# A change to a kernel

A Trainium2 kernel in raw Bass. Each change is traced through the code before it is run; then its result is given, and at the end why.

## The inputs

From the reference program:

~~~python
kernel_name = 'mk_gps_d2_gnn_r8_d6e15e'
~~~

The reference program's inputs, by name, type and shape:

~~~text
x: float32 [6250, 256]
src: int32 [200000]
dst: int32 [200000]
edge_type_8: int32 [200000]
L0_gnn_W: float32 [8, 256, 256]
L0_gnn_W_root: float32 [256, 256]
L0_gnn_bias: float32 [256]
L0_mix_Wqkv: float32 [256, 768]
L0_mix_Wproj: float32 [256, 256]
L0_mix_bproj: float32 [256]
L0_mix_ln_g: float32 [256]
L0_mix_ln_b: float32 [256]
L0_mix_Wg1: float32 [256, 64]
L0_mix_bg1: float32 [64]
L0_mix_Wg2: float32 [64, 256]
L0_mix_bg2: float32 [256]
L0_ffn_W_fx: float32 [256, 512]
L0_ffn_b_fx: float32 [512]
L0_ffn_W_x: float32 [256, 512]
L0_ffn_b_x: float32 [512]
L0_ffn_W_slice: float32 [64, 64]
L0_ffn_b_slice: float32 [64]
L0_ffn_W_q: float32 [64, 64]
L0_ffn_W_k: float32 [64, 64]
L0_ffn_W_v: float32 [64, 64]
L0_ffn_W_out: float32 [512, 256]
L0_ffn_b_out: float32 [256]
L0_ffn_temperature: float32 [1, 8, 1, 1]
L1_gnn_w_neigh: float32 [256, 256]
L1_gnn_w_self: float32 [256, 256]
L1_gnn_b_self: float32 [256]
L1_mix_Wqkv: float32 [1536, 256]
L1_mix_Wout: float32 [256, 512]
L1_mix_bout: float32 [256]
L1_ffn_router_w: float32 [8, 256]
L1_ffn_w1: float32 [8, 256, 256]
L1_ffn_b1: float32 [8, 256]
L1_ffn_w2: float32 [8, 256, 256]
L1_ffn_b2: float32 [8, 256]
~~~

## The kernel

This version passes the check below. Parts that the changes do not touch are left out, as marked.

~~~python
import concourse.bass as bass
from concourse import mybir
from contextlib import ExitStack
FP32 = mybir.dt.float32
BF16 = mybir.dt.bfloat16
I32 = mybir.dt.int32
U16 = mybir.dt.uint16
ALU = mybir.AluOpType
ACT = mybir.ActivationFunctionType
AX = mybir.AxisListType.X
P = 128
N = 6250
C = 256
KC = C // P
NT = -(-N // P)
# ... lines 16 to 18 left out
R = 8
ET = -(-E // P)
GRP = 4
G = -(-ET // GRP)
T = G * GRP
BPB = 4
NPR = -(-(G + NT - 1) // BPB) * BPB
NB = NPR // BPB
CPT = -(-NPR // NT)
# ... lines 28 to 32 left out
SEL = P // GRP + NT - 1
# ... lines 34 to 49 left out
SPB = 6
# ... lines 51 to 53 left out
def build(nc, x, src, dst, etype, gnn0_w, gnn0_root, gnn0_bias, mix_wqkv, mix_wq_t, mix_wproj, mix_bproj,
# ... lines 55 to 59 left out
    with ctx:
        sems = {}
        share = {}
        ended = {}
        def take_turns(lane, step, count):
# ... lines 65 to 73 stand in the diff
                "kv_k_mm kv_v_mm kv_sqk kv_sqv kv_v kv_ss kv_v1 kv_pv kv_root kv_inv kv_n1 kv_n2 kv_n3 kv_krs kv_kn "
                "kv_dots_mm kq_mm kq_add",
                "c_x3 c_st c_ag c_var c_rstd c_xn c_x4_t c_x4t c_x34 c_r c_r_mm"):
            for n_, step_ in enumerate(steps.split()):
                take_turns(f"tile_step_{n_}", step_, NT)
# ... lines 79 to 95 left out
        for lane, steps in (
                ("sum_mm", [("g0_sum_mm", NPR), ("g1_sum_mm", NPR)]),
                ("add", [("g0_add", NPR), ("g1_add", NPR)]),
                ("oh", [("g0_oh", NPR + 3), ("g1_oh", NPR + 2)]),
# ... lines 100 to 106 left out
                ("once_3", [("fs_tok_mm", 1), ("d_f_mm", KC)]),
                ("once_4", [("fs_tok", 4), ("w_comb", KC)]),
                ("once_5", [("fs_tokt_mm", 1), ("b_comb", 1)])):
# ... lines 110 to 120 stand in the diff
            for h in range(RS):
                take_turns(f"rows{h}", f"{step_}_rows{h}", 16 * GRP * len(range(h, G, RS)))
        def sem(name):
            name = share.get(name, (name, 0))[0]
            if name not in sems:
                sems[name] = ctx.enter_context(nc.semaphore(name))
            return sems[name]
# ... lines 128 to 133 left out
        y_table = dram("y_table", (NP * R, C))
        y_rows = y_table.rearrange("(n r) c -> n (r c)", r=R)
# ... lines 136 to 145 left out
        typ_t = sb("typ_t", [P, (NPR + 4) * GRP])
        win = sb("win", [1, NPR + 4], I32)
        cnt_at = sb("cnt_at", [1, NT * CPT], I32)
# ... lines 149 to 157 left out
        ident = sb("ident", [P, P])
        identb = sb("identb", [P, P], BF16)
        iota = sb("iota", [P, P])
        ones = sb("ones", [P, P])
# ... lines 162 to 173 left out
        bank = [ctx.enter_context(nc.psum_tensor(f"bank{i}", [P, 512], FP32)) for i in range(8)]
# ... lines 175 to 177 left out
            def take(self, cols, dt=FP32, parts=P):
                words_ = -(-cols // 2) if dt in (BF16, U16) else cols
                a = arena[0:parts, self.at:self.at + words_]
                self.at += words_
                assert self.at <= 30000, self.at
                return a if dt == FP32 else a.bitcast(dt)
        ar = Arena()
# ... lines 185 to 234 left out
        ar = Arena(sort_at)
        x_at = [ar.take(NPR + 4, BF16) for _ in range(TB)]
        x_sel = [ar.take(SEL * GRP).rearrange("p (n j) -> p n j", j=GRP) for _ in range(TB)]
        assert ar.at <= sort_at + 3 * ECOLS
        ar = Arena()
        w_all = ar.take(KC * R * C).rearrange("p (k n) -> p k n", k=KC)
        w_root = ar.take(KC * C).rearrange("p (k n) -> p k n", k=KC)
        w_k0 = ar.take(KC * C).rearrange("p (k n) -> p k n", k=KC)
# ... lines 243 to 246 left out
        lnb = ar.take(KC)
        lnb_b = ar.take(KC * P).rearrange("p (k n) -> p k n", k=KC)
        bg1_b = ar.take(64)
# ... lines 250 to 258 stand in the diff
        stats = [ar.take(6) for _ in range(2)]
        mv = [ar.take(2) for _ in range(2)]
        veps = [ar.take(16) for _ in range(2)]
        rstd = [ar.take(16) for _ in range(2)]
        gstats = [ar.take(6) for _ in range(2)]
        gmean = [ar.take(2) for _ in range(2)]
        xnt = [ar.take(C) for _ in range(2)]
        ysb = [ar.take(R * C) for _ in range(2)]
# ... lines 267 to 273 stand in the diff
        idx_s = ar.take(CH * GRP, I32)
        oh = [ar.take(GRP * P).rearrange("p (j n) -> p j n", j=GRP) for _ in range(4)]
        off_sq = [ar.take(GRP * P).rearrange("p (j n) -> p j n", j=GRP) for _ in range(2)]
        woh = [ar.take(GRP * P).rearrange("p (j n) -> p j n", j=GRP) for _ in range(2)]
        drow = [ar.take(GRP * P, U16) for _ in range(BPB)]
        tohb = [ar.take(GRP * R, BF16).rearrange("p (j n) -> p j n", j=GRP) for _ in range(BPB)]
        oht = [ar.take(GRP * P, BF16) for _ in range(BPB)]
        wsel = [ar.take(GRP * 3 * R).rearrange("p (j k n) -> p j k n", j=GRP, k=3) for _ in range(2)]
        wgt = [ar.take(GRP) for _ in range(2)]
        rc_rest = ar.take(NT * R).rearrange("p (w r) -> p w r", r=R)
        rc_part = ar.take(NT * R).rearrange("p (w r) -> p w r", r=R)
        ar = Arena(0)
# ... lines 286 to 291 left out
        bdc = ar.take(KC * P).rearrange("p (k n) -> p k n", k=KC)
        cden = ar.take(KC)
        assert ar.at <= KC * R * C
# ... lines 295 to 300 stand in the diff
        m_sig = ar.take(C)
        m_pr = ar.take(C)
        m_prt = ar.take(C)
# ... lines 304 to 309 left out
        assert ar.at <= after_norm0
        ar = Arena()
# ... lines 312 to 365 left out
        ar = Arena(after_a)
# ... lines 367 to 370 left out
        ar = Arena()
# ... lines 372 to 406 left out
        ar = Arena(kv_at)
# ... lines 408 to 421 left out
        ar = Arena(after_c)
# ... lines 423 to 429 left out
        ar = Arena(after_norm0)
# ... lines 431 to 439 left out
        ar = Arena(x4_at)
# ... lines 441 to 444 left out
        s_wt = [ar.take(2) for _ in range(SPB)]
        ar = Arena(after_c)
        assert ar.at <= after_norm0
        s_xt = [ar.take(C) for _ in range(3)]
# ... lines 449 to 451 left out
        def upto(step, value):
            return sem(step), value + share.get(step, (step, 0))[1]
        def due(value):
            return not isinstance(value, int) or value > 0
# ... lines 456 to 478 left out
        def is_last(t):
            return isinstance(t, int) and t == NT - 1
        def rows_of(t):
            return LAST if is_last(t) else P
# ... lines 483 to 494 left out
        def at(v, t):
            return v[:, t, :] if isinstance(t, int) else v[:, bass.ds(t, 1), :].rearrange("p a c -> p (a c)")
        def span(v, start, n):
            return v[:, start:start + n] if isinstance(start, int) else v[:, bass.ds(start, n)]
        def windows(eng, first, n, table=win, most=NT - 1):
            _, ws = nc.values_load_multi_w_load_instructions(
                span(table, first, n), engines=[eng.engine], min_val=0, max_val=most,
                skip_runtime_bounds_check_because="a target is below N, so its window is below NT")
            return list(ws)
# ... lines 504 to 698 left out
                sp.wait_ge(*upto("r_tiles", half + 1))
# ... lines 700 to 724 left out
        def _(pool):
# ... lines 726 to 758 left out
            for t, s, n in node_tiles(pool):
                pool.wait_ge(*upto("n0_var", t + 1))
                alone(pool)
                pool.tensor_tensor(rstd[s][:, 0:1], veps[s][:, 0:1], mhalf[:, 0:1], ALU.pow).then_inc(sem("n0_rstd"), 1)
                if not due(t):
                    pool.wait_ge(*upto("w0_in", 16 * 9))
                pool.tensor_copy(at(acc, t), bias0_b).then_inc(sem("n0_init"), 1)
            pool.wait_ge(*upto("n0_gvar", 1))
            pool.tensor_tensor(grstd[:, :], grstd[:, :], mhalf[:, 0:1].broadcast_to([P, NT]), ALU.pow).then_inc(sem("n0_grstd"), 1)
            pool.wait_ge(*upto("n0_grstd", 1))
            pool.wait_ge(*upto("n0_init", NT))
# ... lines 770 to 793 left out
            pool.iota(tok_i, pattern=[[P, NT]], base=0, channel_multiplier=1).then_inc(sem("zero_t"), 1)
# ... lines 795 to 797 left out
            def scatter(t):
                if t % RB == 0:
                    pool.wait_ge(*upto("r_pos", t // RB + 1))
# ... lines 801 to 834 left out
        def _(act):
            if phase_end(act):
                return
            for t, s, n in skewed(act):
                if s[0] is not None:
                    t_, s_, n_ = s
                    if due(16 * n_):
                        act.wait_ge(*upto(f"n0_y_out{s_}", 16 * n_))
                    for b_ in range(4):
                        act.wait_ge(*upto(f"n0_y_mm{b_}", t_ + 1))
                        act.activation(ysb[s_][:, 512 * b_:512 * b_ + 512], bank[b_][:, :], ACT.Copy).then_inc(sem("n0_y_act"), 1)
                if t[0] is not None:
# ... lines 847 to 853 stand in the diff
                    act.wait_ge(*upto("n0_xnt", t_ + 1))
                    alone(act)
                    act.dma_start(tile(xnt_d, t_), xnt[s_]).then_inc(sem(f"n0_xnt_out{s_}"), 16)
# ... lines 857 to 863 left out
            def load_keys(m):
                act.dma_start(m_xnt, tile(xnt_d, m)).then_inc(sem("m1_in"), 16)
            def load_queries(m, r):
                act.dma_start(m_xnt, tile(xnt_d, m)).then_inc(sem("m2_in"), 16)
# ... lines 868 to 871 left out
            for h, group in enumerate(windows(act, 0, BPB, grp, G - 1)):
                load_targets(group, h)
            for i, m1, m2 in gather_bodies(act):
                groups = windows(act, i * BPB + BPB, BPB, grp, G - 1)
                for h in range(BPB):
                    act.wait_ge(*upto("g0_oh", i * BPB + h + 1))
# ... lines 878 to 891 stand in the diff
                            act.wait_ge(*upto("m1_hg_t", m1))
                        act.activation(hg, g_b, ACT.Gelu, scale=-1.0).then_inc(sem("m1_hg"), 1)
                        act.wait_ge(*upto("m1_hg_t", m1 + 1))
                        if due(m1):
                            act.wait_ge(*upto("m1_hgt_out", 16 * m1))
                        act.activation(hgt, bank[4][0:64, C + 64:C + 64 + P], ACT.Copy).then_inc(sem("m1_hgt"), 1)
                        act.wait_ge(*upto("m1_hgt", m1 + 1))
                        alone(act)
                        act.dma_start(tile(hgt_d, m1), hgt).then_inc(sem("m1_hgt_out"), 16)
                        if is_last(m1):
                            act.wait_ge(*upto("m1_hgt_out", 16 * NT))
                            load_queries(0, P)
                    if m2 is not None and h == 0:
                        act.wait_ge(*upto("m2_g_mm", m2 + 1))
                        if due(m2):
                            act.wait_ge(*upto("m2_pr", m2))
                        act.activation(m_sig, bank[5][:, 0:C], ACT.Sigmoid).then_inc(sem("m2_sig"), 1)
                    if m2 is not None and h == 1:
                        if due(m2):
                            act.wait_ge(*upto("m2_out", m2))
                            alone(act)
                            act.dma_start(rows(xm_d, m2 - 1), m_out).then_inc(sem("m2_st"), 16)
                        if not is_last(m2):
                            act.wait_ge(*upto("m2_g_mm", m2 + 1))
                            alone(act)
                            act.wait_ge(*upto("m2_xb", m2 + 1))
                            alone(act)
                            load_queries(m2 + 1, LAST if isinstance(m2, int) and m2 == NT - 2 else P)
                    if m2 is not None and h == 2:
                        act.wait_ge(*upto("m2_prt_mm", m2 + 1))
                        if due(m2):
                            act.wait_ge(*upto("m2_f_mm", m2))
                        act.activation(m_prt, bank[2][:, 0:C], ACT.Copy).then_inc(sem("m2_prt"), 1)
            act.wait_ge(*upto("m2_out", NT))
# ... lines 926 to 929 left out
            for _, (tb, sb_, nb), (t_, s_, n_), (td, sd, nd) in deep():
                if td is not None:
# ... lines 932 to 934 left out
                    act.activation(a_swt[sd], bank[3][:, :], ACT.Copy).then_inc(sem("f1_swt"), 1)
                if tb is not None:
# ... lines 937 to 939 left out
                    act.activation(a_xnt[sb_], bank[0][:, 0:C], ACT.Copy).then_inc(sem("f1_xnt"), 1)
                if t_ is not None:
# ... lines 942 to 944 left out
                    act.activation(a_ex[s_], a_lg[s_], ACT.Exp).then_inc(sem("f1_ex"), 1)
# ... lines 946 to 956 left out
            for (t, s, n), (tb, sb_, nb), (t_, s_, n_) in stepped():
                if tb is not None:
# ... lines 959 to 962 left out
                    act.activation(a_xnt[sb_], bank[2][:, 0:C], ACT.Copy).then_inc(sem("f2_xnt"), 1)
                    act.wait_ge(*upto("f2_xnt", tb + 1))
                    act.dma_start(tile(xnt3_d, tb), a_xnt[sb_]).then_inc(sem(f"f2_xnt_out{sb_}"), 16)
                if t_ is not None:
                    act.wait_ge(*upto("f2_z_mm", t_ + 1))
                    if due(t_ - 1):
                        act.wait_ge(*upto(f"f2_z_out{s_}", 16 * n_))
                    act.activation(k_z[s_], bank[3][:, 0:C], ACT.Copy).then_inc(sem("f2_z"), 1)
# ... lines 971 to 1039 left out
            def activate(q, s, ex):
# ... lines 1041 to 1043 left out
                for f in range(KC):
                    bias = b1_c[:, bass.ds(ex, 1), f:f + 1].rearrange("p a k -> p (a k)")
# ... lines 1046 to 1060 left out
        def _(dve):
            step = [0]
            def chain(ins):
                step[0] += 1
                ins.then_inc(sem("dve_chain"), 1)
                dve.wait_ge(sem("dve_chain"), step[0])
# ... lines 1067 to 1150 left out
            for b_ in range(TB):
                n_ = min(SEL, NPR - P // GRP * b_)
                dve.scalar_tensor_tensor(x_sel[b_][:, 0:n_, :], p_grp1[:, P // GRP * b_:P // GRP * b_ + n_].unsqueeze(2).broadcast_to([P, n_, GRP]),
                                         x_grp1[:, b_:b_ + 1], x_sub.unsqueeze(1).broadcast_to([P, n_, GRP]),
                                         ALU.is_equal, ALU.mult).then_inc(sem("sel"), 1)
# ... lines 1156 to 1164 left out
            for b_ in range(TB):
                n_ = min(P, T - P * b_)
                dve.wait_ge(*upto("tables_mm", b_ + 1))
                dve.tensor_copy(idx_t[:, P * b_:P * b_ + n_], bank[b_ % 2][:, 0:n_]).then_inc(sem("tables"), 1)
            dve.wait_ge(*upto("sel_mm", 1))
            for k in range(4):
                n_ = min(P, NPR - P * k)
                dve.tensor_tensor(dl_t[:, GRP * P * k:GRP * (P * k + n_)].rearrange("p (n j) -> p n j", j=GRP),
                                  bank[k][:, 0:GRP * n_].rearrange("p (n j) -> p n j", j=GRP),
                                  p_base[:, P * k:P * k + n_].unsqueeze(2).broadcast_to([P, n_, GRP]), ALU.subtract).then_inc(sem("tables"), 1)
            dve.wait_ge(*upto("sel_mm", 2))
            for k in range(4):
                n_ = min(P, NPR - P * k)
                dve.tensor_copy(typ_t[:, GRP * P * k:GRP * (P * k + n_)], bank[4 + k][:, 0:GRP * n_]).then_inc(sem("tables"), 1)
# ... lines 1179 to 1182 left out
            for k in range(KC):
                dve.tensor_scalar(wg1[:, k, :], wg1_raw[:, k, :], lng[:, k:k + 1], None, ALU.mult).then_inc(sem("gate_w"), 1)
                dve.tensor_copy(lnb_b[:, k, :], lnb[:, k:k + 1].broadcast_to([P, P])).then_inc(sem("gate_w"), 1)
            dve.wait_ge(*upto("gate_w_mm", 2))
            chain(dve.tensor_copy(wg1_sum, bank[7][:, 0:64]))
            dve.tensor_tensor(gate_b, bank[6][:, 0:64], bg1_b, ALU.add).then_inc(sem("gate_b"), 1)
            dve.wait_ge(*upto("gate_b", 1))
# ... lines 1190 to 1198 left out
            def one_hots(v, wide, values, g):
                return dve.tensor_tensor(v, iota[:, 0:wide].unsqueeze(1).broadcast_to([P, GRP, wide]),
                                         span(values, g * GRP, GRP).unsqueeze(2).broadcast_to([P, GRP, wide]), ALU.is_equal)
            def to_count(t, ks):
                for k in ks:
                    g = t * CPT + k
# ... lines 1205 to 1216 stand in the diff
                        dve.wait_ge(*upto("n0_t", t_ - 1))
                    dve.tensor_scalar(xn[s_][:, 0:C], xin[s_], mv[s_][:, 0:1], rstd[s_][:, 0:1], ALU.subtract, ALU.mult).then_inc(sem("n0_xn"), 1)
                    to_count(t_, (2, 3))
                    dve.wait_ge(*upto("n0_xn", t_ + 1))
                    if due(t_ - 1):
                        dve.wait_ge(*upto("n0_gmv", t_ - 1))
                    dve.bn_stats(gstats[s_], xn[s_][:, 0:C]).then_inc(sem("n0_gst"), 1)
                    dve.wait_ge(*upto("n0_gst", t_ + 1))
                    alone(dve)
                    dve.bn_aggr(gmean[s_], gstats[s_]).then_inc(sem("n0_gag"), 1)
                    dve.wait_ge(*upto("n0_gag", t_ + 1))
                    dve.tensor_copy(at(gmv, t_), gmean[s_]).then_inc(sem("n0_gmv"), 1)
                if s[0] is not None:
# ... lines 1230 to 1246 stand in the diff
            chain(dve.tensor_scalar(rdeg[:, :], rdeg[:, :], 1.0, None, ALU.max))
            chain(dve.tensor_copy(degm[:, :], rdeg[:, :]))
            chain(dve.reciprocal(rdeg[:, :], rdeg[:, :]))
            chain(dve.tensor_scalar(cnt[:, :, :], cnt[:, :, :], 1.0, None, ALU.max))
            chain(dve.reciprocal(cnt[:, :, :], cnt[:, :, :]))
            rest = cnt[:, :, :]
            for k in range(3):
                part = rc3[:, :, R * k:R * k + R]
                chain(dve.tensor_copy(part, rest))
                if k < 2:
                    chain(dve.tensor_copy(rc_part, part))
                    chain(dve.tensor_tensor(rc_rest, rest, rc_part, ALU.subtract))
# ... lines 1259 to 1261 left out
            def add_sum(pre, p, w, h):
                if isinstance(p, int) and p < 0:
# ... lines 1264 to 1273 left out
            def targets(g, h):
# ... lines 1275 to 1277 left out
                dve.tensor_scalar(oht[h], drow[h], col(node_at, g), None, ALU.is_equal).then_inc(sem("g0_oh"), 1)
            def relations(g, h):
                if due(g - BPB + 1):
                    dve.wait_ge(*upto("g0_wsel", g - BPB + 1))
                one_hots(tohb[h], R, typ_t, g).then_inc(sem("g0_toh"), 1)
            def select(g, h):
                b_ = h % 2
                dve.wait_ge(*upto("g0_toh", g + 1))
# ... lines 1286 to 1288 left out
                dve.tensor_tensor(wsel[b_], tohb[h].unsqueeze(2).broadcast_to([P, GRP, 3, R]),
                                  bank[7][:, 0:GRP * 3 * R].rearrange("p (j k n) -> p j k n", j=GRP, k=3), ALU.mult).then_inc(sem("g0_wsel"), 1)
            def weights(g, h):
# ... lines 1292 to 1295 left out
                dve.tensor_reduce(wgt[b_], wsel[b_].rearrange("p j k n -> p j (k n)"), AX, ALU.add).then_inc(sem("g0_wgt"), 1)
# ... lines 1297 to 1299 left out
                for j in range(GRP):
                    dve.tensor_scalar(woh[b_][:, j, :], iota[:, :], span(dl_t, g * GRP + j, 1), wgt[b_][:, j:j + 1],
                                      ALU.is_equal, ALU.mult).then_inc(sem("g0_woh"), 1)
            for g in range(3):
                targets(g, g)
                relations(g, g)
            select(0, 0)
# ... lines 1307 to 1314 stand in the diff
                    dve.tensor_copy(m_v.rearrange("p (k n) -> p k n", k=KC)[:, :, 0:P],
                                    bank[5][:, 0:C].rearrange("p (k n) -> p k n", k=KC)).then_inc(sem("m1_v"), 1)
                    dve.wait_ge(*upto("g0_add", added))
# ... lines 1318 to 1324 stand in the diff
                        dve.wait_ge(*upto("m1_hg", m))
# ... lines 1326 to 1335 stand in the diff
                    for k in range(KC):
                        dve.tensor_copy(w_qc[:, k, :], bank[4 + k][:, 0:C]).then_inc(sem("m_qc"), 1)
            def mixer_queries(m, h):
                r = rows_of(m)
                if h == 0:
                    dve.wait_ge(*upto("m2_in", 48 * (m + 1)))
                    if due(m):
                        dve.wait_ge(*upto("m2_out", m))
                    dve.tensor_tensor(m_xb[0:r, :], m_x[0:r, :], bproj_b[0:r, :], ALU.add).then_inc(sem("m2_xb"), 1)
                if h == 1:
                    dve.wait_ge(*upto("m2_sig", m + 1))
                    if due(m):
                        dve.wait_ge(*upto("m2_prt_mm", m))
                    dve.tensor_tensor(m_pr, m_sig, bank[4][:, 0:C], ALU.mult).then_inc(sem("m2_pr"), 1)
                if h == 3:
                    dve.wait_ge(*upto("m2_f_mm", m + 1))
                    dve.wait_ge(*upto("m2_xb", m + 1))
                    if due(m):
                        dve.wait_ge(*upto("m2_st", 16 * m))
                    dve.tensor_tensor(m_out, m_xb, bank[3][:, 0:C], ALU.add).then_inc(sem("m2_out"), 1)
# ... lines 1356 to 1361 stand in the diff
                    g = i * BPB + h
                    relations(g + 3, (h + 3) % BPB)
# ... lines 1364 to 1366 left out
                    add_sum("g0", g - 1, ws[h], (h + 3) % BPB)
# ... lines 1368 to 1375 left out
            add_sum("g0", NPR - 1, windows(dve, NPR - 1, 1)[0], 3)
# ... lines 1377 to 1386 left out
            dve.tensor_copy(bx3, bx_c.unsqueeze(2).broadcast_to([P, 4, 3])).then_inc(sem("rtemp"), 1)
            chain(dve.tensor_scalar(rtemp_r, temp_c, 0.1, 5.0, ALU.max, ALU.min))
            dve.reciprocal(rtemp_r, rtemp_r).then_inc(sem("rtemp"), 1)
# ... lines 1390 to 1392 left out
            for k in range(KC):
                dve.tensor_tensor(heads(w_log[:, k, :]), heads(bank[k][:, :]), rtemp_b.unsqueeze(2).broadcast_to([P, 8, 64]), ALU.mult).then_inc(sem("w_log"), 1)
# ... lines 1395 to 1398 left out
            for (t, s, n), (tb, sb_, nb), (t_, s_, n_), _ in deep():
                if tb is not None:
# ... lines 1401 to 1404 left out
                    dve.tensor_scalar(a_xn[tb % 4][:, 0:C], acc[:, tb, :], a_mv[sb_][:, 0:1], a_rstd[sb_], ALU.subtract, ALU.mult).then_inc(sem("f1_xn"), 1)
                if t_ is not None:
# ... lines 1407 to 1410 left out
                    dve.tensor_reduce(a_max[s_], heads(lg[:, :]), AX, ALU.max).then_inc(sem("f1_mx"), 1)
# ... lines 1412 to 1414 left out
                    dve.tensor_tensor(heads(a_lg[s_]), heads(lg[:, :]), a_max[s_].unsqueeze(2).broadcast_to([P, 8, 64]), ALU.subtract).then_inc(sem("f1_lg"), 1)
# ... lines 1416 to 1421 left out
                if t_ is not None:
                    dve.wait_ge(*upto("f1_ex", t_ + 1))
                    dve.tensor_reduce(a_sum[s_], heads(a_ex[s_]), AX, ALU.add).then_inc(sem("f1_sm"), 1)
                    dve.wait_ge(*upto("f1_sm", t_ + 1))
                    dve.reciprocal(a_rsum[s_], a_sum[s_]).then_inc(sem("f1_rs"), 1)
# ... lines 1427 to 1430 left out
                    dve.tensor_tensor(heads(a_sw[s_]), heads(a_ex[s_]), a_rsum[s_].unsqueeze(2).broadcast_to([P, 8, 64]), ALU.mult).then_inc(sem("f1_sw"), 1)
# ... lines 1432 to 1554 left out
            for i, m1, m2 in gather_bodies(dve):
                ws = sum_windows(i)
# ... lines 1557 to 1621 left out
                        dve.tensor_tensor(seen[:, b_ + 1, :], seen[:, b_, :], seen_f, ALU.add).then_inc(sem("r_sel"), 1)
                    else:
                        dve.tensor_copy(seen[:, b_ + 1, :], seen_f).then_inc(sem("r_sel"), 1)
# ... lines 1625 to 1637 left out
                    dve.tensor_tensor(x4_all[:, slots, C + 3], rb[4], rb[5], ALU.mult).then_inc(sem("r_pos"), 1)
# ... lines 1639 to 1661 left out
                dve.tensor_tensor(ours(tile_row, 0), r_row, iota[0:1, 0:NSH], ALU.add).then_inc(sem("r_tiles"), 1)
# ... lines 1663 to 1703 left out
            def weigh(q, h):
                row = s_x[h % 3]
                dve.scalar_tensor_tensor(s_wt[h][:, 0:1], row[:, C + 1:C + 2], col(code, q), row[:, C + 2:C + 3], ALU.is_equal, ALU.mult).then_inc(sem("s_wt"), 1)
                dve.tensor_copy(s_tok[h], row.bitcast(I32)[:, C:C + 1]).then_inc(sem("s_wt"), 1)
                dve.wait_ge(*upto("s_wt", 3 * q + 2))
                dve.tensor_tensor(s_wt[h][:, 1:2], s_wt[h][:, 0:1], row[:, C + 3:C + 4], ALU.add).then_inc(sem("s_wt"), 1)
            dve.wait_ge(*upto("w_moe_in", 64))
            for i in expert_tiles(dve):
                ex = windows(dve, i * SPB, SPB, tile_exp, NE - 1)
                for h in range(SPB):
                    q = i * SPB + h
                    dve.wait_ge(*upto("s_t_mm", q + 1))
                    if due(q - 2):
                        dve.wait_ge(*upto("s_h_mm", q - 2))
                    dve.tensor_copy(s_xt[h % 3], bank[h % 2][:, 0:C]).then_inc(sem("s_xt"), 1)
# ... lines 1719 to 1722 left out
            dve.wait_ge(*upto("s_wt", 3 * NST))
# ... lines 1724 to 1727 left out
        def _(pe):
            mm = pe.matmul
            def transposes(dst_, src_, n_=KC):
                for k in range(n_):
                    last = pe.transpose(dst_[:, P * k:P * k + P], src_[:, P * k:P * k + P], ident[:, :])
                return last
# ... lines 1734 to 1739 left out
            with pe.If(unsorted > 0):
                pe.wait_ge(*upto("q_start", 3))
                for w in target_windows(pe):
# ... lines 1743 to 1747 left out
                    mm(bank[5][0:EROWS, 1:2], ones[0:EROWS, 0:EROWS], total, start=True, stop=True).then_inc(sem("q_offs_mm"), 1)
# ... lines 1749 to 1757 left out
            for b_ in range(TB):
                if due(b_ - 1):
                    pe.wait_ge(*upto("tables", b_ - 1))
                mm(bank[b_ % 2][:, 0:P], r_idx[:, P * b_:P * b_ + P], ident[:, :], start=True, stop=True).then_inc(sem("tables_mm"), 1)
# ... lines 1762 to 1764 left out
            for v, b0_ in ((r_dst, 0), (r_typ, 4)):
# ... lines 1766 to 1768 left out
                for b_ in range(TB):
                    p0, p1 = P // GRP * b_, min(P // GRP * b_ + SEL, NPR)
                    for k in range(p0 // P, (p1 - 1) // P + 1):
                        a_, z_ = max(p0, P * k), min(p1, P * k + P)
                        last = mm(bank[b0_ + k][:, GRP * (a_ - P * k):GRP * (z_ - P * k)], v[:, P * b_:P * b_ + P],
                                  x_sel[b_][:, a_ - p0:z_ - p0, :].rearrange("p n j -> p (n j)"), start=False, stop=False, skip_group_check=True)
# ... lines 1775 to 1778 left out
            for k in range(KC):
                last = mm(bank[7][:, 0:64], ones[:, :], wg1[:, k, :], start=k == 0, stop=k == KC - 1)
            last.then_inc(sem("gate_w_mm"), 1)
            for k in range(KC):
                last = mm(bank[6][:, 0:64], lnb_b[:, k, :], wg1_raw[:, k, :], start=k == 0, stop=k == KC - 1)
            last.then_inc(sem("gate_w_mm"), 1)
# ... lines 1785 to 1801 stand in the diff
                    t_, s_, n_ = s
                    pe.wait_ge(*upto("n0_xnt", t_ + 1))
                    for b_ in range(4):
                        if due(t_):
                            pe.wait_ge(*upto("n0_y_act", 4 * (t_ - 1) + b_ + 1))
                        for k in range(KC):
                            last = mm(bank[b_][:, :], xnt[s_][:, P * k:P * k + P], w_all[:, k, 512 * b_:512 * b_ + 512], start=k == 0, stop=k == KC - 1)
                        last.then_inc(sem(f"n0_y_mm{b_}"), 1)
                if tc is not None:
                    t_, s_, n_ = t
                    pe.wait_ge(*upto("n0_xn", t_ + 1))
# ... lines 1813 to 1833 stand in the diff
                pe.wait_ge(*upto(f"{pre}_landed", (group & 511) + 1))
                alone(pe)
                slot = group & (RS - 1)
# ... lines 1837 to 1842 left out
            def look(g, h, w):
# ... lines 1844 to 1846 left out
                for j in range(GRP):
                    last = mm(bank[7][:, 3 * R * j:3 * R * (j + 1)], oht[h][:, P * j:P * j + P], at(rc3, w), start=True, stop=True)
                last.then_inc(sem("g0_look_mm"), 1)
            ws = windows(pe, 0, 2)
            for g in range(2):
                look(g, g, ws[g])
            def mixer_keys(m, h):
# ... lines 1854 to 1864 stand in the diff
                    if due(m):
                        pe.wait_ge(*upto("m1_v", m))
                        pe.wait_ge(*upto("m1_root", m))
                    for k in range(KC):
                        mm(bank[5][:, 0:C], m_xnt[:, P * k:P * k + P], w_v0[:, k, :], start=k == 0, stop=k == KC - 1)
                    for k in range(KC):
# ... lines 1871 to 1885 stand in the diff
            def mixer_context(h):
                if h == 1:
                    pe.wait_ge(*upto("w_mix_in", 80))
                    pe.wait_ge(*upto("m_bdc", KC))
                    pe.wait_ge(*upto("m1_hgt", NT))
                    pe.wait_ge(*upto("m1_root", NT))
                    pe.wait_ge(*upto("m1_v", NT))
                    for i_ in range(KC):
                        for j in range(KC):
                            last = mm(bank[4 + i_][:, P * j:P * j + P], w_qt[:, j, P * i_:P * i_ + P], bdc[:, j, :], start=True, stop=True)
                        last.then_inc(sem("m_qc_mm"), 1)
            def mixer_queries(m, h):
                if h == 0:
# ... lines 1899 to 1901 left out
                    if due(m):
                        pe.wait_ge(*upto("m2_pr", m))
                        pe.wait_ge(*upto("m2_sig", m))
# ... lines 1905 to 1907 left out
                    mm(bank[5][:, 0:C], m_hgt, wg2, start=False, stop=True).then_inc(sem("m2_g_mm"), 1)
                if h == 2:
                    pe.wait_ge(*upto("m2_pr", m + 1))
                    if due(m):
                        pe.wait_ge(*upto("m2_prt", m))
                    transposes(bank[2], m_pr).then_inc(sem("m2_prt_mm"), 1)
                if h == 3:
                    pe.wait_ge(*upto("m2_prt", m + 1))
                    if due(m):
                        pe.wait_ge(*upto("m2_out", m))
                    for k in range(KC):
                        last = mm(bank[3][:, 0:C], m_prt[:, P * k:P * k + P], w_proj[:, k, :], start=k == 0, stop=k == KC - 1)
                    last.then_inc(sem("m2_f_mm"), 1)
            for i, m1, m2 in gather_bodies(pe):
                ws = windows(pe, i * BPB + 2, BPB)
# ... lines 1923 to 1942 left out
            mm(bank[2][:, 0:8], ones[0:1, :], rtemp_r, start=True, stop=True).then_inc(sem("wl_mm"), 1)
# ... lines 1944 to 2112 left out
                last.then_inc(sem("r_rank_mm"), 1)
# ... lines 2114 to 2129 left out
                    mm(bank[5][:, 0:8], ones_b[:, :], seen[:, HB, :], start=True, stop=True).then_inc(sem("r_count_mm"), 1)
            ranks(NBT - 1)
            pe.wait_ge(*upto("r_tiles", 1))
            mm(bank[5][:, 8:16], ones_b[:, :], seen[:, NBT, :], start=True, stop=True).then_inc(sem("r_count_mm"), 1)
            pe.wait_ge(*upto("r_tiles", 2))
# ... lines 2135 to 2141 left out
                transposes(bank[h % 2], s_x[h % 3][:, 0:C]).then_inc(sem("s_t_mm"), 1)
# ... lines 2143 to 2151 left out
                last.then_inc(sem("s_h_mm"), 1)
# ... lines 2153 to 2208 left out
~~~

## The check

Each version is built for the chip and then run in the instruction-level simulator with its race detector on. The run must end, and the outputs must be finite and agree with the reference within bounds. A version can fail by a data race, a semaphore race, a deadlock, NaN or inf, wrong values, a read of memory that it has not written, or a refusal by the build. The simulator fills memory that was never written with NaN and refuses most reads of bytes that still belong to an earlier tile.

## Change 1, to the kernel above

~~~diff
--- before.py
+++ after.py
@@ -65,9 +65,9 @@
             share[step] = (lane, ended.get(lane, 0))
             ended[lane] = ended.get(lane, 0) + count
         for steps in (
-                "n0_t n0_xnt n0_xn n0_var n0_rstd n0_init n0_gst n0_gag n0_gmv n0_st n0_ag n0_km n0_km_mm "
+                "n0_t n0_xnt n0_xn n0_var n0_rstd n0_init n0_gst n0_gag n0_gmv n0_st n0_ag "
                 "n0_y_mm0 n0_y_mm1 n0_y_mm2 n0_y_mm3",
-                "m1_k_mm m1_v_mm m1_ek m1_v m1_ctx_mm m1_root m1_ga m1_gate m1_hg m1_hg_t m1_hgt m2_xb m2_g_mm m2_sig m2_pr m2_prt_mm m2_prt m2_f_mm m2_out",
+                "m1_k_mm m1_v_mm m1_red m1_low m1_gap m1_old m1_ekt_mm m1_ek m1_v m1_ctx_mm m1_root m1_ga m1_gate m1_hg m1_hg_t m1_hgt m2_xb m2_g_mm m2_sig m2_pr m2_prt_mm m2_prt m2_f_mm m2_out",
                 "f1_x1 f1_st f1_ag f1_var f1_rstd f1_xn f1_t f1_xnt f1_l_mm f1_mx f1_lg f1_ex f1_sm f1_rs f1_sw "
                 "f1_swt_mm f1_swt f1_u_mm",
                 "f2_o_mm f2_x2 f2_st f2_ag f2_var f2_rstd f2_xn f2_t f2_xnt f2_z_mm f2_z f2_keep",
@@ -110,11 +110,11 @@
             for step_, count_ in steps:
                 take_turns(lane, step_, count_)
         for lane, first, count_, then_ in (
-                ("early_0", "ct_oh", 2 * NT * CPT, "s_t_mm"), ("early_1", "ct_mm", NT * CPT, "s_xt"), ("early_2", "g0_toh", NPR + 3, "s_h_mm"),
+                ("early_0", "ct_oh", NT * CPT, "s_t_mm"), ("early_1", "ct_mm", NT * CPT, "s_xt"), ("early_2", "g0_toh", NPR + 3, "s_h_mm"),
                 ("early_3", "g0_look_mm", NPR + 2, "s_h"), ("early_4", "g0_wsel", NPR + 1, "s_y_mm"), ("early_5", "g0_wgt", NPR + 1, "s_y"),
                 ("early_6", "edges_in", 48, "s_out"), ("early_7", "w0_in", 16 * 9, "w_moe_in"), ("early_8", "gate_w", 4, "s_t"),
-                ("early_9", "gate_w_mm", 2, "s_wt"), ("early_a", "gate_b", 1, "r_sel"), ("early_b", "kmax", 1, "r_pos"),
-                ("early_c", "kmax_mm", 1, "r_rank_mm"), ("early_d", "negmax", 1, "r_tiles"), ("early_e", "zerob", 1, "r_count_mm")):
+                ("early_9", "gate_w_mm", 2, "s_wt"), ("early_a", "gate_b", 1, "r_sel"), ("early_b", "kmax", 0, "r_pos"),
+                ("early_c", "kmax_mm", 0, "r_rank_mm"), ("early_d", "negmax", 0, "r_tiles"), ("early_e", "zerob", 1, "r_count_mm")):
             take_turns(lane, first, count_)
             take_turns(lane, then_, 0)
         for step_ in ("g0", "g1"):
@@ -250,9 +250,6 @@
         wg1_sum = ar.take(64)
         gate_b = ar.take(64)
         bias0_b = ar.take(C)
-        kmax = ar.take(NT * KC).rearrange("p (t k) -> p t k", k=KC)
-        kmax1 = ar.take(KC)
-        negmax = ar.take(C, FP32, 1)
         after_weights0 = ar.at
         xin = [ar.take(C) for _ in range(2)]
         xn = [ar.take(C + 1) for _ in range(2)]
@@ -267,7 +264,7 @@
         after_norm0 = max(ar.at, 13400)
         ar = Arena(after_norm0)
         c_oh = [ar.take(GRP * P, BF16).rearrange("p (j n) -> p j n", j=GRP) for _ in range(CPT)]
-        c_toh = [ar.take(GRP * R, BF16).rearrange("p (j n) -> p j n", j=GRP) for _ in range(CPT)]
+        c_toh = [ar.take(CPT * GRP * R, BF16).rearrange("p (j n) -> p j n", n=R) for _ in range(2)]
         zerob = ar.take(512, BF16)
         ar = Arena(after_norm0)
         ring = ar.take(RS * GRP * C)
@@ -295,6 +292,13 @@
         ar = Arena(after_weights0)
         m_xnt = ar.take(C)
         m_ek = ar.take(C)
+        m_ekt = ar.take(C)
+        m_ctx = ar.take(KC * (P + 1)).rearrange("p (k n) -> p k n", k=KC)
+        m_red = ar.take(KC)
+        m_low = ar.take(KC)
+        m_old = ar.take(KC)
+        m_gap = ar.take(KC)
+        m_keep = ar.take(KC)
         m_v = ar.take(2 * (P + 1))
         m_hgt = ar.take(P, FP32, 64)
         m_x = ar.take(C)
@@ -847,7 +851,7 @@
                     t_, s_, n_ = t
                     act.wait_ge(*upto("n0_t", t_ + 1))
                     if due(t_ - 1):
-                        act.wait_ge(*upto("n0_km_mm", t_ - 1))
+                        act.wait_ge(*upto("n0_y_mm3", t_ - 1))
                     if due(16 * n_):
                         act.wait_ge(*upto(f"n0_xnt_out{s_}", 16 * n_))
                     act.activation(xnt[s_], bank[4][:, 0:C], ACT.Copy).then_inc(sem("n0_xnt"), 1)
@@ -878,14 +882,21 @@
                     alone(act)
                     load_targets(groups[h], h)
                     if m1 is not None and h == 1:
-                        act.wait_ge(*upto("m1_k_mm", m1 + 1))
+                        act.wait_ge(*upto("m1_gap", m1 + 1))
                         if due(m1):
-                            act.wait_ge(*upto("m1_ctx_mm", m1))
-                        act.activation(m_ek, bank[4][:, 0:C], ACT.Exp).then_inc(sem("m1_ek"), 1)
+                            act.wait_ge(*upto("m1_ekt_mm", m1))
+                        for k in range(KC):
+                            act.activation(m_ekt[:, P * k:P * k + P], bank[4][:, P * k:P * k + P], ACT.Exp, bias=m_low[:, k:k + 1]).then_inc(sem("m1_ekt"), 1)
+                        act.activation(m_keep, m_gap, ACT.Exp).then_inc(sem("m1_ekt"), 1)
                         act.wait_ge(*upto("m1_v_mm", m1 + 1))
                         alone(act)
                         if not is_last(m1):
                             load_keys(m1 + 1)
+                    if m1 is not None and h == 2:
+                        act.wait_ge(*upto("m1_ekt_mm", m1 + 1))
+                        if due(m1):
+                            act.wait_ge(*upto("m1_ctx_mm", m1))
+                        act.activation(m_ek, bank[6][:, 0:C], ACT.Copy).then_inc(sem("m1_ek"), 1)
                     if m1 is not None and h == 3:
                         act.wait_ge(*upto("m1_gate", m1 + 1))
                         if due(m1):
@@ -1205,12 +1216,15 @@
                     if due(g - CPT + 1):
                         dve.wait_ge(*upto("ct_mm", g - CPT + 1))
                     one_hots(c_oh[k], P, dl_t, g).then_inc(sem("ct_oh"), 1)
-                    one_hots(c_toh[k], R, typ_t, g).then_inc(sem("ct_oh"), 1)
             dve.memset(zerob, 0.0).then_inc(sem("zerob"), 1)
             for t, s, n in skewed(dve):
                 if t[0] is not None:
                     t_, s_, n_ = t
                     variance("n0", xin[s_], stats[s_], mv[s_], veps[s_][:, 0:1], t_, (f"n0_in{s_}", 16 * (n_ + 1)))
+                    if due(t_ - 1):
+                        dve.wait_ge(*upto("ct_mm", CPT * (t_ - 1)))
+                    dve.tensor_tensor(c_toh[s_], iota[:, 0:R].unsqueeze(1).broadcast_to([P, CPT * GRP, R]),
+                                      span(typ_t, t_ * (CPT * GRP), CPT * GRP).unsqueeze(2).broadcast_to([P, CPT * GRP, R]), ALU.is_equal).then_inc(sem("ct_toh"), 1)
                     to_count(t_, (0, 1))
                     dve.wait_ge(*upto("n0_rstd", t_ + 1))
                     if due(t_ - 1):
@@ -1230,17 +1244,10 @@
                     t_, s_, n_ = s
                     if t[0] is not None:
                         to_count(t[0], (4, 5, 6, 7, 8))
-                    dve.wait_ge(*upto("n0_km_mm", t_ + 1))
-                    dve.tensor_reduce(at(kmax, t_), bank[6][:, 0:C].rearrange("p (k n) -> p k n", k=KC)[:, :, 0:rows_of(t_)],
-                                      AX, ALU.max).then_inc(sem("n0_km"), 1)
                 elif t[0] is not None:
                     to_count(t[0], (4, 5, 6, 7, 8))
             dve.wait_ge(*upto("n0_gmv", NT))
             dve.tensor_scalar(grstd[:, :], gmv[:, :, 1], EPS, None, ALU.add).then_inc(sem("n0_gvar"), 1)
-            dve.wait_ge(*upto("n0_km", NT))
-            dve.tensor_reduce(kmax1, kmax.rearrange("p t k -> p k t"), AX, ALU.max).then_inc(sem("kmax"), 1)
-            dve.wait_ge(*upto("kmax_mm", 1))
-            dve.tensor_scalar(negmax, bank[0][0:1, 0:C], -1.0, None, ALU.mult).then_inc(sem("negmax"), 1)
             dve.wait_ge(*upto("ct_mm", NT * CPT))
             chain(dve.tensor_copy(cnt[:, :, :], bank[7][:, 0:NT * R].rearrange("p (w r) -> p w r", r=R)))
             chain(dve.tensor_reduce(rdeg[:, :], cnt[:, :, :], AX, ALU.add))
@@ -1307,8 +1314,28 @@
             weights(0, 0)
             def gmv_at(m):
                 return gmv[:, m, 0:1] if isinstance(m, int) else gmv[:, bass.ds(m, 1), 0:1].rearrange("p a k -> p (a k)")
+            def context_so_far(m):
+                dve.wait_ge(*upto("m1_ctx_mm", m))
+                dve.wait_ge(*upto("m1_ekt", 3 * m))
+                for k in range(KC):
+                    dve.scalar_tensor_tensor(m_ctx[:, k, :], m_ctx[:, k, :], m_keep[:, k:k + 1], bank[2 + k][:, 0:P + 1],
+                                             ALU.mult, ALU.add).then_inc(sem("m1_acc"), 1)
             def mixer_keys(m, h, added):
+                if h == 0 and due(m):
+                    context_so_far(m)
                 if h == 1:
+                    r = rows_of(m)
+                    dve.wait_ge(*upto("m1_k_mm", m + 1))
+                    dve.tensor_reduce(m_red, bank[4][:, 0:C].rearrange("p (k n) -> p k n", k=KC)[:, :, 0:r], AX, ALU.max, negate=True).then_inc(sem("m1_red"), 1)
+                    dve.wait_ge(*upto("m1_red", m + 1))
+                    if due(m):
+                        dve.wait_ge(*upto("m1_ekt", 3 * m))
+                    dve.tensor_tensor(m_low, m_old, m_red, ALU.min).then_inc(sem("m1_low"), 1)
+                    dve.wait_ge(*upto("m1_low", m + 1))
+                    dve.tensor_tensor(m_gap, m_low, m_old, ALU.subtract).then_inc(sem("m1_gap"), 1)
+                    dve.wait_ge(*upto("m1_gap", m + 1))
+                    dve.tensor_copy(m_old, m_low).then_inc(sem("m1_old"), 1)
+                    dve.wait_ge(*upto("m1_old", m + 1))
                     dve.wait_ge(*upto("m1_v_mm", m + 1))
                     if due(m):
                         dve.wait_ge(*upto("m1_ctx_mm", m))
@@ -1318,7 +1345,7 @@
                     dve.tensor_tensor(at(acc, m), at(acc, m), bank[5][:, C:2 * C], ALU.add).then_inc(sem("m1_root"), 1)
                     dve.wait_ge(*upto("m1_root", m + 1))
                 if h == 2:
-                    dve.wait_ge(*upto("m1_ek", m + 1))
+                    dve.wait_ge(*upto("m1_ekt", 3 * m + 3))
                     dve.scalar_tensor_tensor(g_a, wg1_sum, gmv_at(m), bank[4][:, C:C + 64], ALU.mult, ALU.subtract).then_inc(sem("m1_ga"), 1)
                     dve.wait_ge(*upto("m1_ga", m + 1))
                     if due(m):
@@ -1326,10 +1353,11 @@
                     dve.scalar_tensor_tensor(g_b, g_a, col(grstd, m), gate_b, ALU.mult, ALU.subtract).then_inc(sem("m1_gate"), 1)
             def mixer_context(h):
                 if h == 0:
-                    dve.wait_ge(*upto("m1_ctx_mm", NT))
+                    context_so_far(NT)
+                    dve.wait_ge(*upto("m1_acc", KC * NT))
                     for k in range(KC):
-                        chain(dve.reciprocal(cden[:, k:k + 1], bank[2 + k][:, P:P + 1]))
-                        chain(dve.tensor_scalar(bdc[:, k, :], bank[2 + k][:, 0:P], cden[:, k:k + 1], None, ALU.mult))
+                        chain(dve.reciprocal(cden[:, k:k + 1], m_ctx[:, k, P:P + 1]))
+                        chain(dve.tensor_scalar(bdc[:, k, :], m_ctx[:, k, 0:P], cden[:, k:k + 1], None, ALU.mult))
                         dve.tensor_tensor(bdc[:, k, :], bdc[:, k, :], bd32[:, :], ALU.mult).then_inc(sem("m_bdc"), 1)
                 if h == 2:
                     dve.wait_ge(*upto("m_qc_mm", 2))
@@ -1356,6 +1384,8 @@
             for k in range(KC):
                 c_ = (P + 1) * k + P
                 dve.memset(m_v[:, c_:c_ + 1], 1.0).then_inc(sem("m1_ones"), 1)
+            chain(dve.memset(m_ctx, 0.0))
+            chain(dve.memset(m_old, 1e30))
             for i, m1, m2 in gather_bodies(dve):
                 ws = sum_windows(i)
                 for h in range(BPB):
@@ -1785,17 +1815,18 @@
             pe.wait_ge(*upto("gate_b", 1))
             pe.wait_ge(*upto("zerob", 1))
             mm(bank[7][:, :], zerob[:, 0:P], zerob, start=True, stop=False, skip_group_check=True)
-            def count(t, ks, ws):
+            def count(t, ks, ws, s):
                 for k in ks:
                     g = t * CPT + k
-                    pe.wait_ge(*upto("ct_oh", 2 * g + 2))
+                    pe.wait_ge(*upto("ct_oh", g + 1))
+                    pe.wait_ge(*upto("ct_toh", t + 1))
                     for j in range(GRP):
                         last = mm(bank[7][:, bass.ds(ws[k - ks[0]], R)],
-                                  c_oh[k][:, j, :], c_toh[k][:, j, :], start=False, stop=False, skip_group_check=True)
+                                  c_oh[k][:, j, :], c_toh[s][:, GRP * k + j, :], start=False, stop=False, skip_group_check=True)
                     last.then_inc(sem("ct_mm"), 1)
-            def count_beside(t, ks):
+            def count_beside(t, ks, s):
                 if t is not None:
-                    count(t, ks, windows(pe, t * CPT + ks[0], len(ks), cnt_at, (NT - 1) * R))
+                    count(t, ks, windows(pe, t * CPT + ks[0], len(ks), cnt_at, (NT - 1) * R), s)
             for t, s, n in skewed(pe):
                 tc = t[0]
                 if s[0] is not None:
@@ -1813,21 +1844,9 @@
                     if due(t_):
                         pe.wait_ge(*upto("n0_xnt", t_))
                     transposes(bank[4], xn[s_]).then_inc(sem("n0_t"), 1)
-                    count_beside(tc, (0, 1, 2, 3))
-                if s[0] is not None:
-                    t_, s_, n_ = s
-                    if due(t_):
-                        pe.wait_ge(*upto("n0_km", t_))
-                    for m in range(KC):
-                        for k in range(KC):
-                            last = mm(bank[6][:, P * m:P * m + P], w_k0[:, k, P * m:P * m + P], xnt[s_][:, P * k:P * k + P], start=k == 0, stop=k == KC - 1)
-                    last.then_inc(sem("n0_km_mm"), 1)
-                count_beside(tc, (4, 5, 6, 7, 8))
-            pe.wait_ge(*upto("kmax", 1))
+                    count_beside(tc, (0, 1, 2, 3), t[1])
+                count_beside(tc, (4, 5, 6, 7, 8), t[1])
             pe.wait_ge(*upto("n0_y_act", 4 * NT))
-            for k in range(KC):
-                last = mm(bank[0][0:1, P * k:P * k + P], kmax1[:, k:k + 1], ident[:, :], start=True, stop=True)
-            last.then_inc(sem("kmax_mm"), 1)
             if phase_end(pe):
                 return
             def sum_rows(pre, p, group, lhs, h):
@@ -1854,11 +1873,11 @@
                 if h == 0:
                     pe.wait_ge(*upto("m1_in", 16 * (m + 1)))
                     if due(m):
-                        pe.wait_ge(*upto("m1_ek", m))
+                        pe.wait_ge(*upto("m1_ekt", 3 * m))
                         pe.wait_ge(*upto("m1_hgt", m))
-                    mm(bank[4][:, 0:C], ones[0:1, :], negmax, start=True, stop=False)
-                    for k in range(KC):
-                        mm(bank[4][:, 0:C], m_xnt[:, P * k:P * k + P], w_k0[:, k, :], start=False, stop=k == KC - 1)
+                    for n_ in range(KC):
+                        for k in range(KC):
+                            mm(bank[4][:, P * n_:P * n_ + P], w_k0[:, k, P * n_:P * n_ + P], m_xnt[:, P * k:P * k + P], start=k == 0, stop=k == KC - 1)
                     for k in range(KC):
                         last = mm(bank[4][:, C:C + 64], m_xnt[:, P * k:P * k + P], wg1[:, k, :], start=k == 0, stop=k == KC - 1)
                     last.then_inc(sem("m1_k_mm"), 1)
@@ -1871,15 +1890,21 @@
                         last = mm(bank[5][:, C:2 * C], m_xnt[:, P * k:P * k + P], w_root[:, k, :], start=k == 0, stop=k == KC - 1)
                     last.then_inc(sem("m1_v_mm"), 1)
                 if h == 2:
+                    pe.wait_ge(*upto("m1_ekt", 3 * m + 3))
+                    if due(m):
+                        pe.wait_ge(*upto("m1_ek", m))
+                    transposes(bank[6], m_ekt).then_inc(sem("m1_ekt_mm"), 1)
+                if h == 3:
                     r = rows_of(m)
+                    if due(m):
+                        pe.wait_ge(*upto("m1_acc", KC * m))
                     pe.wait_ge(*upto("m1_ek", m + 1))
                     pe.wait_ge(*upto("m1_v", m + 1))
                     pe.wait_ge(*upto("m1_ones", KC))
                     for k in range(KC):
                         last = mm(bank[2 + k][:, 0:P + 1], m_ek[0:r, P * k:P * k + P], m_v[0:r, (P + 1) * k:(P + 1) * (k + 1)],
-                                  start=isinstance(m, int) and m == 0, stop=is_last(m), skip_group_check=True)
+                                  start=True, stop=True)
                     last.then_inc(sem("m1_ctx_mm"), 1)
-                if h == 3:
                     pe.wait_ge(*upto("m1_hg", m + 1))
                     alone(pe)
                     pe.transpose(bank[4][0:64, C + 64:C + 64 + P], hg, ident[:, :]).then_inc(sem("m1_hg_t"), 1)
~~~

### Trace

1. Hunks in order.
 - Step lanes: `n0_km n0_km_mm` go; `m1_red m1_low m1_gap m1_old m1_ekt_mm` join the m1 list, so lanes shift.
 - Early lanes: `ct_oh` halves to NT*CPT; `kmax`, `kmax_mm`, `negmax` count 0.
 - Arena: `kmax/kmax1/negmax` go; `c_toh` becomes 2 slots of CPT*GRP rows; `m_ekt m_ctx m_red m_low m_old m_gap m_keep` are added before `m_v`.
 - ACT: the `xnt` wait becomes `n0_y_mm3`; three Exp per tile at h==1; a copy of bank 6 at h==2.
 - DVE: one `c_toh` per tile, max reductions removed, a running maximum and `m_ctx` accumulation, two memsets.
 - PE: `count` takes a slot, km and kmax matmuls go, keys come out transposed, bank 6 transposes, context at h==3 with `start=True`.

2. Count path. DVE writes `c_toh[s_]` after `ct_mm >= CPT*(t_-1)`. For t=0 and t=1 there is no wait and the slots are fresh. At t=2 the value is 9, so tile 0, the previous user of slot 0, is finished. At t=48 it is 423, covering tiles 0..46. PE waits `ct_oh >= g+1` and `ct_toh >= t+1`, then reads row `GRP*k+j`, at most 35 of 36. `c_oh[k]` still waits `ct_mm >= g-8`. The last `typ_t` read ends at group 440, which the old per-group code also reached (`ct_mm` totals NT*CPT). When `tc` is None, `count_beside` returns before indexing with `t[1]`. DVE at t needs only counts of t-2, issued by PE two trips earlier, so no cycle is formed.

3. Removed waits in the norm loop. `xnt[s_]` for tile t replaces tile t-2; its readers are the four y matmul groups and the DMA. `n0_y_mm3 >= t-1` covers tile t-2, and b_=3 is the last PE group, with PE matmuls completing in program order. The `n0_xnt_out` wait remains. Bank 4 is held by `n0_xnt`. Bank 0 is freed by `n0_y_act >= 4*NT`, which stays on PE.

4. New overlays. Relative to `after_weights0`: xin 0–512, xn 512–1026, stats 1026–1038, mv to 1042, veps to 1074, rstd to 1106, gstats to 1118, gmean to 1122, xnt[0] 1122–1378. New: m_xnt 0, m_ek 256, m_ekt 512, m_ctx 768–1026, the five small ones 1026–1036, m_v 1036–1294. The early memset of m_v columns 128 and 257 now hits words 1164 and 1293, inside xnt[0], which tile 48 used last. Does DVE reach it too soon? PE reads end before `look`, which follows `n0_y_act >= 4*NT`; `select(0, 0)` precedes the memset and consumes bank 7 written by `look`. The store of xnt[0] by ACT is the other reader. ACT issues `load_targets` after its norm loop, and `targets` on DVE consumes `drow`; whether ACT waits for the last `n0_xnt_out` between those falls in omitted lines. `load_keys` later rereads `xnt_d`, so such a wait is needed somewhere, but its position is unseen. No fault is shown. `m_ctx` lies on xn, whose transposes precede the last `ct_mm`, and `m_old` on stats[0], used by DVE. About 520 words are added in a region where xin through ysb take 5730; `assert ar.at <= after_norm0` has ample slack.

5. Running maximum. Keys: `w_k0` block as lhsT against `m_xnt` gives channel by node, so the per-node-column reduce gives a channel maximum, and `negate=True` makes it -max. Trip 0: m_old=1e30, m_low=-max, m_gap≈-1e30, m_keep=exp(-1e30)=0, m_ctx=0. `context_so_far(1)` gives 0*0+ctx. Trip m: keep=exp(low_new-low_old)=exp(oldmax-newmax), the right rescale, and Exp with bias m_low stays at or below 1 for counted nodes. The reduce limits the last tile to 106 columns, and the context matmul to `0:r`. The added DVE operations read at most one PSUM tensor.

6. DVE-to-DVE hazards: each of m1_red, m1_low, m1_gap, m1_old is waited for before the next use. m_low and m_gap are rewritten after `m1_ekt >= 3*m`, when all three activations of the earlier tile are complete. Could m_keep be overwritten before `context_so_far` reads it? For tile m ACT waits `m1_gap >= m+1`; DVE issues `context_so_far(m)` at h==0 before that gap, and the Trainium skill describes the VectorE queue as strict FIFO. The read therefore precedes the overwrite. `m_ctx` across trips is ordered through PE: `m1_acc >= KC*m`, then `m1_ctx_mm`, then DVE.

7. Banks. Bank 4: DVE reduces, ACT exps after `m1_gap`, DVE reads the gate after `m1_ekt >= 3*m+3`, PE writes hg_t after `m1_hg`, and the next keys wait for `m1_ekt >= 3*m` and `m1_hgt >= m`. Bank 6: PE waits `m1_ek >= m`, ACT waits `m1_ekt_mm`; earlier, `gate_b` ended its setup use. Other gather users of bank 6 would be in the omitted lines. Banks 2 and 3: PE waits `m1_acc`, DVE waits `m1_ctx_mm`; m2's use follows `m_bdc`. Each context group now starts and stops in one tile, consistent with `first_mm` clearing the bank.

8. Deadlock. PE h0 k_mm → DVE h1 gap → ACT h1 ekt → PE h2 transposes → ACT h2 ek → PE h3 context; ACT h3 hg → PE hg_t. DVE h2 gate needs only ACT h1. ACT h1 also needs v_mm, from PE h0, which needs the previous tile's m1_v and m1_root. DVE h0 of the next trip needs PE h3. At the end `context_so_far(NT)` waits 49 and 147, both reached.

9. Shared lanes. m1_old follows n0_init on lane 5. Can it run before Pool's `n0_init` wait? At h==1 DVE's printed `add_sum("g0", g - 1, ...)` for p=0 consumes a sum of gathered rows; Pool's `n0_init >= NT` wait stands ahead of the remaining Pool code. Old m1_root on that lane had the same dependence through acc. m1_low follows n0_var: Pool's wait precedes `n0_rstd`, which DVE waits on. m1_red follows n0_xn: PE's last wait precedes the final `ct_mm`. m1_ekt, m1_acc and ct_toh have no lane entry and use their own semaphores; their total is not computable from what is printed.

10. Weighing: no fault follows from the printed lines. The riskiest new access is the `m_v` ones memset over xnt[0], closed for PE by `n0_y_act >= 4*NT` before `look`, with the DMA side resting on an omitted line. Next are bank 6 and the semaphore total. The forecast is a pass.

Verdict before the run: it passes the check (chance of passing: 75 in 100).

### Result

The version passed the check. It also gave the right result on a Trainium2 chip.

## Why change 1 passed

A near version failed with a data race:

~~~text
PsumBankConflict: PSUM bank conflict (core 0): DVE READ(bank4) and the earlier Activation READ(bank4) both use PSUM bank 4, partitions 0-31, and nothing orders them: the earlier instruction is Activation instruction #303 and engine DVE is only synchronized with Activation instructions through #294.
Prior Instruction I-4151 : ACT Activation out=[dt.float32@arena_set+7236:[[30000, 128], [1, 128]]] in=[dt.float32@bank4_set+128:[[512, 128], [1, 128]], dt.float32@arena_set+7625:[[30000, 128], [1, 1]], 1, 0] func=ActivationFunctionType.Exp  update:S[tile_step_6]++1
[cut]
~~~

From that version to this one:

~~~diff
--- before.py
+++ after.py
@@ -68,5 +68,5 @@
                 "n0_t n0_xnt n0_xn n0_var n0_rstd n0_init n0_gst n0_gag n0_gmv n0_st n0_ag "
                 "n0_y_mm0 n0_y_mm1 n0_y_mm2 n0_y_mm3",
-                "m1_k_mm m1_v_mm m1_red m1_low m1_gap m1_old m1_ekt m1_ekt_mm m1_acc m1_ek m1_v m1_ctx_mm m1_root m1_ga m1_gate m1_hg m1_hg_t m1_hgt m2_xb m2_g_mm m2_sig m2_pr m2_prt_mm m2_prt m2_f_mm m2_out",
+                "m1_k_mm m1_v_mm m1_red m1_low m1_gap m1_old m1_ekt_mm m1_ek m1_v m1_ctx_mm m1_root m1_ga m1_gate m1_hg m1_hg_t m1_hgt m2_xb m2_g_mm m2_sig m2_pr m2_prt_mm m2_prt m2_f_mm m2_out",
                 "f1_x1 f1_st f1_ag f1_var f1_rstd f1_xn f1_t f1_xnt f1_l_mm f1_mx f1_lg f1_ex f1_sm f1_rs f1_sw "
                 "f1_swt_mm f1_swt f1_u_mm",
@@ -1346,5 +1346,5 @@
                     dve.wait_ge(*upto("m1_root", m + 1))
                 if h == 2:
-                    dve.wait_ge(*upto("m1_k_mm", m + 1))
+                    dve.wait_ge(*upto("m1_ekt", 3 * m + 3))
                     dve.scalar_tensor_tensor(g_a, wg1_sum, gmv_at(m), bank[4][:, C:C + 64], ALU.mult, ALU.subtract).then_inc(sem("m1_ga"), 1)
                     dve.wait_ge(*upto("m1_ga", m + 1))
~~~

The easiest place to break is bank 4. For each tile ACT reads columns 0 to 255 with two Exp instructions, and DVE reads the gate columns `bank[4][:, C:C + 64]` of the same bank. Before the change DVE waited `m1_ek`, which then marked ACT's bank 4 read. Now `m1_ek` marks a copy from bank 6, and the gate read uses another wait: `dve.wait_ge(*upto("m1_ekt", 3 * m + 3))`. ACT increments `m1_ekt` three times per tile, twice for the bank 4 Exps and once for `m_keep`, so the full count means both bank reads are complete.

The near version waited only `m1_k_mm` at `m + 1`. That shows PE has written the bank, not that ACT has finished reading it. Its message names an ACT Exp reading `bank4_set+128`, the second key block, and an unordered DVE read of bank 4. The DVE instruction is not printed; it is likely the `g_a` operation, whose wait differs.

The rule is in the message and the Trainium skill's PSUM page: two engines on the same bank and quadrant must be ordered, even read against read and at disjoint columns. By that page the near version could harm a chip run too, if the two reads overlap in time; not run there.

The trace in hindsight. Step 7 decided it: "DVE reads the gate after `m1_ekt >= 3*m+3`" is the line the near version lacked, though step 10 ranked the `m_v` memset over xnt[0] as riskier.

Step 2 is false in "returns before indexing with t[1]": the argument `t[1]` is evaluated at the call, which is harmless because `t` is subscripted there anyway. Step 2 is also false in "DVE at t needs only counts of t-2": that holds for `c_toh`, but the `c_oh[k]` write waits `ct_mm` at `g - CPT + 1`, which is group k of tile t-1. PE issues that count in the previous trip, so there is still no cycle. Step 8 is false in "DVE h2 gate needs only ACT h1": it also waits `m1_ga` at `m + 1` and, after the first tile, `m1_hg` at `m`, set by ACT in the previous trip. That adds no cycle.

Steps 4, 7 and 9 left the last `n0_xnt_out` wait, other users of bank 6 and the semaphore total to unseen lines. The pass shows that the build fits and that the detector reported no fault there.

To carry over. When a change moves a producer to another PSUM bank, recheck each wait that used its semaphore to order a second engine on the old bank, and count every increment of the replacement, reads against reads included.
